# A change to a kernel

A Trainium2 kernel in raw Bass. Each change is traced through the code before it is run; then its result is given, and at the end why.

## The inputs

From the reference program:

~~~python
kernel_name = 'mk_adaln_d2_jaxref_r4_17a8da'
~~~

The reference program's inputs, by name, type and shape:

~~~text
L0_attn_x: float32 [4, 1024, 256]
L0_attn_Wq: float32 [256, 256]
L0_attn_bq: float32 [256]
L0_attn_Wk: float32 [256, 256]
L0_attn_bk: float32 [256]
L0_attn_Wv: float32 [256, 256]
L0_attn_bv: float32 [256]
L0_attn_Wo: float32 [256, 256]
L0_attn_bo: float32 [256]
L0_ffn_gamma_light: float32 [256]
L0_ffn_wq_light: float32 [256, 512]
L0_ffn_wkv_light: float32 [256, 1024]
L0_ffn_wo_light: float32 [512, 256]
L0_ffn_q_routing_token: float32 [256]
L0_ffn_kv_routing_token: float32 [256]
L0_ffn_gamma_heavy: float32 [256]
L0_ffn_wq_heavy: float32 [256, 512]
L0_ffn_wkv_heavy: float32 [1024, 256]
L0_ffn_wo_heavy: float32 [512, 256]
L0_c: float32 [4, 256]
L0_wmod: float32 [256, 1536]
L1_attn_time_decay: float32 [256]
L1_attn_time_mix_k: float32 [256]
L1_attn_time_mix_v: float32 [256]
L1_attn_time_mix_r: float32 [256]
L1_attn_Wk: float32 [256, 256]
L1_attn_Wv: float32 [256, 256]
L1_attn_Wr: float32 [256, 256]
L1_attn_Wo: float32 [256, 256]
L1_ffn_wqkv: float32 [2, 256, 1536]
L1_ffn_q_scale: float32 [2, 64]
L1_ffn_k_scale: float32 [2, 64]
L1_ffn_wo: float32 [2, 512, 256]
L1_ffn_ln_g: float32 [2, 256]
L1_ffn_ln_b: float32 [2, 256]
L1_ffn_w1: float32 [2, 256, 1364]
L1_ffn_b1: float32 [2, 1364]
L1_ffn_w2: float32 [2, 682, 256]
L1_ffn_b2: float32 [2, 256]
L1_c: float32 [4, 256]
L1_wmod: float32 [256, 1536]
~~~

## The kernel

This version passes the check below. Parts that the changes do not touch are left out, as marked.

~~~python
from contextlib import ExitStack
import numpy as np
import concourse.bass as bass
from concourse import mybir
F32 = mybir.dt.float32
BF16 = mybir.dt.bfloat16
I32 = mybir.dt.int32
ACT = mybir.ActivationFunctionType
ALU = mybir.AluOpType
AX_X = mybir.AxisListType.X
P = 128
B, T, D = 4, 1024, 256
DK = D // P
TP = T + 1
NB = 512
NBLK = T // NB
WIN = 128
NW = T // WIN
A_H, A_HD = 16, 16
A_G = 4
HEADS, DH = 8, 64
HID = HEADS * DH
HM = HID // P
NQ, NKV, FETCH = 256, 512, 9.0 / 8.0
# ... lines 25 to 28 left out
LN_EXP = "natural_log_exp_and_others"
LN_EPS = 1e-5
NORM2_MIN = 1e-24
LN2 = float(np.log(2.0))
LN_SHIFT = 20
ONE = 1
def upto(i, per, k):
    return i * per + k
class Chain:
    def __init__(self, eng, sem, i, per):
        self.eng, self.sem, self.i, self.per, self.n = eng, sem, i, per, 0
# ... lines 40 to 47 left out
        self.nc, self.ctx, self.tag, self.sems = nc, ctx, tag, []
    def sb(self, name, shape, dt=F32):
        return self.ctx.enter_context(self.nc.sbuf_tensor(f"{self.tag}_{name}", shape, dt))
    def ps(self, name, shape=(P, 512), dt=F32):
        return self.ctx.enter_context(self.nc.psum_tensor(f"{self.tag}_{name}", list(shape), dt))
    def sem(self, name):
        if not self.sems:
            self.ctx.callback(self.clear)
        self.sems.append(self.nc.alloc_semaphore(f"{self.tag}_{name}"))
        self.nc.sync.sem_inc(self.sems[-1], ONE)
        return self.sems[-1]
# ... lines 59 to 61 left out
def col(b, off, n):
    return bass.ds(b * TP + 1 + off, n)
# ... lines 64 to 72 left out
        s_load, s_exp, s_c, s_mm, s_v, s_zero = (s.sem(x) for x in ("load", "exp", "c", "mm", "v", "zero"))
        MOD = g["MOD"]
# ... lines 75 to 130 left out
        xc, sq, h, hs = (s.sb(n, [P, DK, NB]) for n in ("xc", "sq", "h", "hs"))
        lv, rs, l2, r2 = (s.sb(n, [P, NB]) for n in ("lv", "rs", "l2", "r2"))
        p_mean, p_var, p_nn = s.ps("p_mean"), s.ps("p_var"), s.ps("p_nn")
        s_mean, s_xc, s_sq, s_var, s_rs, s_v, s_a, s_h = (
            s.sem(x) for x in ("mean", "xc", "sq", "var", "rs", "v", "a", "h"))
        s_h2, s_nn, s_n2, s_r2, s_rt, s_st, s_out, s_load, s_y = (
            s.sem(x) for x in ("h2", "nn", "n2", "r2_", "rt", "st", "out", "load", "y"))
        MOD, X, Y = g["MOD"], g["X"], g["Y"]
# ... lines 139 to 234 left out
def split_stage(nc, g, d):
    with ExitStack() as ctx:
        s = Scope(nc, ctx, "sp")
        wqk = s.sb("wqk", [P, DK, 4, P])
        wv = s.sb("wv", [P, DK, D])
        bqk, bv = s.sb("bqk", [P, 4]), s.sb("bv", [P, D])
        xc, sq, hn = (s.sb(n, [P, DK, NB]) for n in ("xc", "sq", "hn"))
        lv, rs = s.sb("lv", [P, NB]), s.sb("rs", [P, NB])
# ... lines 243 to 247 left out
        p_v = [s.ps(f"p_v{k}") for k in range(2)]
# ... lines 249 to 251 left out
        X, MOD = g["X"], g["MOD"]
# ... lines 253 to 257 left out
        with nc.Block() as block:
# ... lines 259 to 332 left out
            def _(dve):
                dve.wait_ge(s_load, ONE + 64)
                dve.wait_ge(s_ini, ONE + 2)
                for b, c, i in blocks(dve):
# ... lines 337 to 342 left out
                    dve.wait_ge(s_rs, ONE + i + 1)
                    for k in range(DK):
                        link(dve.tensor_tensor(xc[:, k, :], xc[:, k, :], rs[:, :], ALU.mult))
                    dve.wait_ge(s_pv, ONE + 2 * i)
# ... lines 347 to 352 left out
                    for x in range(4):
                        dve.wait_ge(s_px, ONE + upto(i, 4, x + 1))
                        dve.tensor_scalar(f[:, x, :], p_x[x][:, :], bqk[:, x:x + 1], float(A_HD) ** -0.5 if x < 2 else 1.0,
                                          ALU.add, ALU.mult).then_inc(s_fe, 1)
                    dve.wait_ge(s_out, ONE + 16 * 28 * i)
                    for n in range(2):
                        dve.wait_ge(s_pv, ONE + upto(i, 2, n + 1))
                        for q in range(2):
                            ins = dve.tensor_tensor(v[:, 2 * n + q, :, 0:A_HD],
                                                    p_v[n][:, q * D:(q + 1) * D].rearrange("p (h e) -> p h e", e=A_HD),
                                                    bv[:, :].rearrange("p (h e) -> p h e", e=A_HD), ALU.add)
                        ins.then_inc(s_ve, 1)
                    dve.wait_ge(s_c1, ONE + i + 1)
                    dve.wait_ge(s_fe, ONE + 4 * i + 4)
                    dve.wait_ge(s_r2, ONE + i)
# ... lines 368 to 374 stand in the diff
    steps = [(n, kt) for n in range(2) for kt in range(4 * n + 4)]
    units = [(t, c, j) for t in range(NT) for c in range(t // 4 + 1) for j in range(4)]
    NS, NU = 4 * len(steps), len(units)
    PER_STEP = -(-NU // (len(steps) - 2))
    with ExitStack() as ctx:
        s = Scope(nc, ctx, "ca")
# ... lines 381 to 383 left out
        mp, nm, m_r = s.sb("mp", [P, NT, 2, 4]), s.sb("nm", [P, NT, 4]), s.sb("m_r", [P, NT, 4])
        n3 = s.sb("n3", [P, NT, 4, 32], BF16)
        mt = s.sb("mt", [P, T], BF16)
        pt = s.sb("pt", [P, 2, 4, 512])
        osb, rden = s.sb("osb", [P, 2, 512]), s.sb("rden", [P, 2, 512])
        mqk, mkq, idb = (s.sb(n, [P, P], BF16) for n in ("mqk", "mkq", "idb"))
        den = s.sb("den", [P, P])
        p_1 = [s.ps(f"p_1{n}") for n in range(2)]
        p_s = [s.ps(f"p_s{n}") for n in range(4)]
        p_o, p_m = s.ps("p_o"), s.ps("p_m")
        names = "load ini lda ldb ldc s1 mxa mxb dv mt me md st ex pv oe dn rd on".split()
        (s_load, s_ini, s_lda, s_ldb, s_ldc, s_s1, s_mxa, s_mxb, s_dv, s_mt, s_me, s_md, s_st, s_ex, s_pv, s_oe, s_dn, s_rd,
         s_on) = (s.sem(x) for x in names)
        s_ld = (s_lda, s_ldb, s_ldc)
        s_mx = (s_mxa, s_mxb)
# ... lines 399 to 405 left out
        with nc.Block() as block:
            @block.sync
            def _(sp):
                for dst, name in ((mqk, "mqk"), (mkq, "mkq"), (idb, "idb"), (den, "den")):
                    sp.dma_start(dst[:, :], d[name]).then_inc(s_load, 16)
                def load(r, u):
# ... lines 412 to 418 left out
                def maxima(r, u):
                    sp.wait_ge(s_me, ONE + r + 1)
                    for j in range(4):
                        sp.dma_start(qs[u][R0:R0 + 3, j, :], mt[32 * j:32 * j + 3, :]).then_inc(s_md, 16)
# ... lines 423 to 425 left out
                def body(r, u):
                    sp.wait_ge(s_pv, ONE + NS * r)
                    load(r + 2, (u + 2) % RING)
                    maxima(r + 1, (u + 1) % RING)
# ... lines 430 to 440 left out
            def _(pool):
# ... lines 442 to 446 left out
                def body(r, i, u, more):
                    for n in range(2):
                        pool.wait_ge(s_rd, ONE + upto(r, 2, n + 1))
                        pool.wait_ge(s_oe, ONE + upto(r, 2, n + 1))
                        pool.tensor_tensor(OA[:, bass.ds(r, 1), n * 512:(n + 1) * 512], osb[:, n:n + 1, :], rden[:, n:n + 1, :],
                                           ALU.mult).then_inc(s_on, 1)
                rounds(pool, body)
            @block.tensor
            def _(pe):
# ... lines 456 to 475 left out
                def scores(r, u, st):
                    n, kt = steps[st]
                    c0 = max(0, kt * P - n * 512)
                    diag = kt * P >= n * 512
                    for j in range(4):
                        pe.wait_ge(s_ex, ONE + upto(r, NS, max(0, 4 * st - 3 + j)))
                        ins = pe.matmul(p_s[j][:, c0:512], ks[u][0:R0 + 3, j, kt * P:(kt + 1) * P],
                                        qs[u][0:R0 + 3, j, n * 512 + c0:(n + 1) * 512], start=True, stop=not diag)
                        if diag:
                            ins = pe.matmul(p_s[j][:, c0:c0 + P], idb[:, :], mkq[:, :], start=False, stop=True)
                        ins.then_inc(s_st, 1)
                def values(r, u, st):
                    n, kt = steps[st]
                    c0 = max(0, kt * P - n * 512)
                    for j in range(4):
                        if j == 0 and kt == 0:
                            pe.wait_ge(s_oe, ONE + upto(r, 2, n))
                        pe.wait_ge(s_ex, ONE + upto(r, NS, 4 * st + j + 1))
                        pe.matmul(p_o[32 * j:32 * j + 32, c0:512], vg[u][:, kt, j, :], pt[:, st % 2, j, c0:512],
                                  start=(kt == 0), stop=(kt == 4 * n + 3), tile_position=(0, 32 * j)).then_inc(s_pv, 1)
                def denominators(r, n):
                    pe.wait_ge(s_oe, ONE + upto(r, 2, n + 1))
# ... lines 498 to 501 left out
                def body(r, i, u, more):
                    pe.wait_ge(s_md, ONE + 64 * (r + 1))
                    done = 0
                    for st in range(len(steps)):
                        scores(r, u, st)
                        if more:
                            upper = min(NU, PER_STEP * (st + 1))
                            for n in range(done, upper):
                                first_pass(r + 1, i + (u + 1) // RING, (u + 1) % RING, n)
                            done = upper
                        if st:
                            values(r, u, st - 1)
                        if st == 6:
                            pe.wait_ge(s_me, ONE + r + 1)
                            pe.wait_ge(s_rd, ONE + 2 * r)
                            denominators(r, 0)
                    values(r, u, len(steps) - 1)
                    pe.wait_ge(s_rd, ONE + 2 * r + 1)
                    if more:
                        turn_maxima(r + 1)
                        pe.wait_ge(s_me, ONE + r + 2)
                    denominators(r, 1)
# ... lines 524 to 530 stand in the diff
                        for j in range(4):
                            act.wait_ge(s_st, ONE + upto(r, NS, 4 * st + j + 1))
                            act.wait_ge(s_pv, ONE + upto(r, NS, max(0, 4 * st - 7 + j)))
                            act.activation(pt[:, st % 2, j, c0:512], p_s[j][:, c0:512], ACT.Exp).then_inc(s_ex, 1)
                rounds(act, body)
            @block.vector
            def _(dve):
                dve.wait_ge(s_ini, ONE + 2 + RING)
                def maximum(r, n):
# ... lines 540 to 542 left out
                    dve.tensor_reduce(mp[:, t, c, j:j + 1], p_1[n % 2][:, 0:c1 - c0], AX_X, ALU.max).then_inc(s_mx[n % 2], 1)
# ... lines 544 to 570 left out
                def body(r, i, u, more):
                    done = 0
                    for st in range(len(steps)):
                        if more:
                            upper = min(NU, PER_STEP * (st + 1))
                            for n in range(done, upper):
                                maximum(r + 1, n)
                            done = upper
                        if st == 4:
                            copy_sums(r, 0)
                        if st == 6:
                            reciprocals(r, 0)
                        if st == len(steps) - 2 and more:
                            split_maxima(r + 1)
                    copy_sums(r, 1)
                    if more:
                        copy_turned(r + 1)
                    reciprocals(r, 1)
                rounds(dve, body)
    with ExitStack() as ctx:
        s = Scope(nc, ctx, "co")
        wo = s.sb("wo", [P, A_G, D])
        bo = s.sb("bo", [P, DK])
        t_ = s.sb("t", [P, DK, NB])
        p_w = [s.ps(f"p_w{k}") for k in range(DK)]
        s_load, s_mm, s_t, s_x = (s.sem(x) for x in ("load", "mm", "t_", "x"))
        X, MOD = g["X"], g["MOD"]
# ... lines 598 to 632 left out
def routing_stage(nc, g, d):
    with ExitStack() as ctx:
        s = Scope(nc, ctx, "ro")
        CH = T // 16
        S, t, e, sc, gt, eq, cs, sel, f, one = (s.sb(n, [P, CH]) for n in "S t e sc gt eq cs sel f one".split())
# ... lines 638 to 640 left out
        mx, u, nm, sm, L, Tt, C, cnt, tk, need = (s.sb(n, [P, 1]) for n in "mx u nm sm L Tt C cnt tk need".split())
        row, row8, rowr = s.sb("row", [1, P]), s.sb("row8", [1, 8]), s.sb("rowr", [1, P])
        slots, fs = s.sb("slots", [8, T]), s.sb("fs", [8, T])
        p_row, p_one, p_t = s.ps("p_row"), s.ps("p_one"), s.ps("p_t")
# ... lines 645 to 648 left out
        with nc.Block() as block:
# ... lines 650 to 704 left out
            def _(dve):
# ... lines 706 to 726 left out
                with dve.Fori(0, NBITS) as i:
# ... lines 728 to 730 left out
                    dve.tensor_scalar(gt[:, :], sc[:, :], C[:, :], 0.0, ALU.is_ge, ALU.add,
                                      accum_out=cnt[:, :]).then_inc(s_bv, 1)
# ... lines 733 to 754 left out
                dve.tensor_tensor(f[:, :], f[:, :], sc[:, :], ALU.add).then_inc(s_fin, 1)
                dve.wait_ge(s_tr, ONE + 1)
                dve.tensor_copy(g["SLOT"][:, :], p_t[:, 0:64]).then_inc(s_low, 1)
                dve.tensor_copy(g["FAC"][:, :], p_t[:, 64:128]).then_inc(s_low, 1)
def window_stage(nc, g, d, tag, local, layer=0):
    with ExitStack() as ctx:
        s = Scope(nc, ctx, tag)
# ... lines 762 to 782 stand in the diff
            mask = s.sb("mask", [P, 5, KW], BF16)
            idb = s.sb("idb", [P, P], BF16)
# ... lines 785 to 802 stand in the diff
                src = d["local"][layer] if local else d["light"]
                for dst, name in ((wq, "wq"), (wk, "wk"), (wv, "wv"), (wo, "wo")):
                    sp.dma_start(dst[:, :, :], src[name].rearrange("(k p) n -> p k n", p=P)).then_inc(s_load, 16)
                sp.dma_start(gam[:, :], src["gam"]).then_inc(s_load, 16)
                if local:
                    sp.dma_start(mask[:, :, :], d["mask"]).then_inc(s_load, 16)
                    sp.dma_start(idb[:, :], d["idb"]).then_inc(s_load, 16)
                    sp.dma_start(tab[:, :, :], d["tab"]).then_inc(s_load, 16)
# ... lines 811 to 995 stand in the diff
        NTL = T // P
        wq, wk, wv = (s.sb(n, [P, DK, HID]) for n in ("wq", "wk", "wv"))
        wo = s.sb("wo", [P, HM, D])
        gam = s.sb("gam", [P, DK])
# ... lines 1000 to 1006 left out
        pr, pt = s.sb("pr", [P, 2, NKV]), s.sb("pt", [P, 2, NKV])
        nm, sm = s.sb("nm", [P, 2]), s.sb("sm", [P, 2])
        os_ = s.sb("os", [P, 2, HM, P])
        rt = s.sb("rt", [P, 2, D])
        sb_, fb = s.sb("sb", [P, T]), s.sb("fb", [P, T])
# ... lines 1012 to 1014 left out
        ps, p_t, p_o, p_f = [s.ps(f"ps{i}") for i in range(2)], s.ps("p_t"), s.ps("p_o"), s.ps("p_f")
        names = "load in tr te oh ga ge f fe pj pe sc mx ex rs pr tp tc o oe r re st x out".split()
        (s_load, s_in, s_tr, s_te, s_oh, s_ga, s_ge, s_f, s_fe, s_pj, s_pe, s_sc, s_mx, s_ex, s_rs, s_pr,
         s_tp, s_tc, s_o, s_oe, s_r, s_re, s_st, s_x, s_out) = (s.sem(x) for x in names)
        X, Y, MOD, SLOT, FAC = g["X"], g["Y"], g["MOD"], g["SLOT"], g["FAC"]
# ... lines 1020 to 1207 left out
        wv, wr, wo = (s.sb(n, [P, DK, D]) for n in ("wv", "wr", "wo"))
        pv = s.sb("pv", [P, 3, DK])
# ... lines 1210 to 1214 left out
        p_v, p_r, p_w = ([s.ps(f"{n}{k}") for k in range(DK)] for n in ("p_v", "p_r", "p_w"))
        names = "load ini d om scan t in v r ve re w oo x".split()
        s_load, s_ini, s_d, s_om, s_scan, s_t, s_in, s_v, s_r, s_ve, s_re, s_w, s_oo, s_x = (s.sem(x) for x in names)
        X, Y, MOD = g["X"], g["Y"], g["MOD"]
# ... lines 1219 to 1308 left out
        xc, sq, hn = (s.sb(n, [P, DK, NB]) for n in ("xc", "sq", "hn"))
        lv, rs = s.sb("lv", [P, NB]), s.sb("rs", [P, NB])
# ... lines 1311 to 1314 left out
        p_w = [s.ps(f"p_w{k}") for k in range(DK)]
        names = "load mean xc sq var rs a v hn a_ ge hh w y".split()
        s_load, s_mean, s_xc, s_sq, s_var, s_rs, s_l, s_v, s_hn, s_a, s_ge, s_hh, s_w, s_y = (s.sem("s" + x) for x in names)
        Y, Z = g["Y"], g["Z"]
# ... lines 1319 to 1394 left out
def output_stage(nc, g, d, out, last=True):
    with ExitStack() as ctx:
        s = Scope(nc, ctx, "out")
        s_x, s_out = s.sem("x"), s.sem("o")
        X, Y, MOD = g["X"], g["Y"], g["MOD"]
        with nc.Block() as block:
# ... lines 1401 to 1411 left out
            def _(sp):
                with sp.Fori(0, B) as b:
                    for k in range(DK):
                        sp.wait_ge(s_x, ONE + upto(b, DK, k + 1))
                        sp.dma_start(out[k * P:(k + 1) * P, bass.ds(b * T, T)], X[:, k, bass.ds(b * T, T)]).then_inc(s_out, 16)
                sp.wait_ge(s_out, ONE + 16 * B * DK)
def build(nc, d, out, stages=99, dump=None):
    with ExitStack() as ctx:
        g = {}
        def keep(name, shape, dt=F32):
            g[name] = ctx.enter_context(nc.sbuf_tensor(f"g_{name}", shape, dt))
# ... lines 1423 to 1427 left out
        for name in ("ones", "ident", "blk64", "rot64"):
            keep(name, [P, P])
        for name in ("s_dram", "slot_dram", "f_dram"):
            g[name] = nc.dram_tensor(name, [2 * B, T], F32, kind="Internal").ap()
        g["part_dram"] = nc.dram_tensor("part_dram", [3, 2, B * A_G, 64, T], BF16, kind="Internal").ap()
        g["v_dram"] = nc.dram_tensor("v_dram", [B * A_G, T // P, P, P], F32, kind="Internal").ap()
        modulation_stage(nc, g, d)
        if stages >= 1:
            with ExitStack() as c1:
# ... lines 1437 to 1443 stand in the diff
            routing_stage(nc, g, d)
            window_stage(nc, g, d, "li", False)
        if stages >= 3:
            routed_stage(nc, g, d)
        if stages >= 4:
# ... lines 1449 to 1455 stand in the diff
                window_stage(nc, g, d, f"lo{layer}", True, layer)
                mlp_stage(nc, g, d, f"ml{layer}", layer)
        output_stage(nc, g, d, out, last=stages >= 5)
def zero_columns(nc, g, name):
    with ExitStack() as ctx:
        s_zero = Scope(nc, ctx, "zc" + name).sem("zero")
        with nc.Block() as block:
            @block.gpsimd
# ... lines 1464 to 1470 stand in the diff
    i = np.arange(P)
    c = {"ones": np.full((P, P), 1.0 / D, np.float32), "ident": np.eye(P, dtype=np.float32)}
    c["blk64"] = (i[:, None] // 64 == i[None, :] // 64).astype(np.float32)
    rot = np.zeros((P, P), np.float32)
    for p in range(P):
        rot[p + 32 if p % 64 < 32 else p - 32, p] = -1.0 if p % 64 < 32 else 1.0
    c["rot64"] = rot
# ... lines 1478 to 1504 left out
    sc = (base[None, :] ** power[:, None]).astype(np.float32)
    sc = np.concatenate([sc, sc], -1)
# ... lines 1507 to 1578 left out
~~~

## The check

Each version is built for the chip and then run in the instruction-level simulator with its race detector on. The run must end, and the outputs must be finite and agree with the reference within bounds. A version can fail by a data race, a semaphore race, a deadlock, NaN or inf, wrong values, a read of memory that it has not written, or a refusal by the build. The simulator fills memory that was never written with NaN and refuses most reads of bytes that still belong to an earlier tile.

## Change 1, to the kernel above

~~~diff
--- before.py
+++ after.py
@@ -368,7 +368,7 @@
                     dve.wait_ge(s_c2, ONE + i)
                     dve.tensor_tensor(r1[:, :, :], f[:, :, :], part[:, 0, :, :], ALU.subtract).then_inc(s_r1, 1)
 def causal_stage(nc, g, d):
-    QP, KP = (0, 0, 1, 0, 1, 2), (0, 1, 0, 2, 1, 0)
+    QP, KP = (2, 1, 0, 1, 0, 0), (0, 1, 2, 0, 1, 0)
     R0 = 6 * A_HD
     NR, RING = B * A_G, 3
     NT = T // P
@@ -524,7 +524,7 @@
                 rounds(pe, body)
             @block.scalar
             def _(act):
-                act.preload_act_table_set(LN_EXP)
+                act.preload_act_table_set("exp_and_others")
                 def body(r, i, u, more):
                     for st, (n, kt) in enumerate(steps):
                         c0 = max(0, kt * P - n * 512)
@@ -762,21 +762,23 @@
         KW = 2 * WIN if local else WIN
         RN = 2 if local else 1
         MH = HM // RN
+        NJ, NE = 2 * RN, 2 * RN * MH
         wq, wk, wv = (s.sb(n, [P, DK, HID]) for n in ("wq", "wk", "wv"))
         wo = s.sb("wo", [P, HM, D])
         gx = s.sb("gx", [P, DK, WIN])
-        qt = s.sb("qt", [P, HM, WIN])
+        qt = s.sb("qt", [P, 2, HM, WIN])
         kt = s.sb("kt", [P, HM, 2, WIN])
         v = s.sb("v", [P, 2, HID])
-        pr = s.sb("pr", [P, 2, MH, KW])
+        pr = s.sb("pr", [P, 2, 2, MH, KW])
         pt = s.sb("pt", [P, 2, 512])
         os_ = s.sb("os", [P, HM, WIN])
-        nm, sm = s.sb("nm", [P, 2, MH]), s.sb("sm", [P, 2, MH])
-        p_p, p_v, p_t, p_o = s.ps("p_p"), s.ps("p_v"), s.ps("p_t"), s.ps("p_o")
+        nm, sm = s.sb("nm", [P, 2, 2, MH]), s.sb("sm", [P, 2, 2, MH])
+        p_q, p_v, p_t, p_o = s.ps("p_q"), s.ps("p_v"), s.ps("p_t"), s.ps("p_o")
         p_s = [s.ps(f"p_s{e}") for e in range(2)]
-        names = "load ini gx pq pk pv qe ke ve sc mx ex rs pr tr te o oe wo out ss ro sq x1 n a rt rn".split()
-        (s_load, s_ini, s_gx, s_pq, s_pk, s_pv, s_qe, s_ke, s_ve, s_sc, s_mx, s_ex, s_rs, s_pr, s_tr, s_te,
-         s_o, s_oe, s_wo, s_out, s_ss, s_ro, s_sq, s_x1, s_n, s_a, s_rt, s_rn) = (s.sem(x) for x in names)
+        names = "load ini gx pq pk pv qe ke ve sc mx ex rs pr tr tea teb o oe wo out ss ro sq x1 n rn a rt ad".split()
+        (s_load, s_ini, s_gx, s_pq, s_pk, s_pv, s_qe, s_ke, s_ve, s_sc, s_mx, s_ex, s_rs, s_pr, s_tr, s_tea, s_teb,
+         s_o, s_oe, s_wo, s_out, s_ss, s_ro, s_sq, s_x1, s_n, s_rn, s_a, s_rt, s_ad) = (s.sem(x) for x in names)
+        s_te = (s_tea, s_teb)
         X, Y, Z, MOD = g["X"], g["Y"], g.get("Z"), g["MOD"]
         if local:
             gam = s.sb("gam", [P, 2])
@@ -785,18 +787,25 @@
             tab = s.sb("tab", [P, 4, T])
             sq, xe, n2, ta, tb = (s.sb(n, [P, 2, 512]) for n in ("sq", "xe", "n2", "ta", "tb"))
             p_ss, p_ro = s.ps("p_ss"), s.ps("p_ro")
-            loads = ((wq, "lwq"), (wk, "lwk"), (wv, "lwv"))
+            p_k, p_w, p_tt = p_q, p_v, (p_t, p_t)
             NLOAD = 8
         else:
             gam = s.sb("gam", [P, DK])
+            p_k, p_w = s.ps("p_k"), p_v
+            p_tt = (p_t, s.ps("p_t2"))
             NLOAD = 5
-        def windows(eng):
+        def windows(eng, body):
+            last = NW // 2 - 1
             with eng.Fori(0, B) as b:
-                with eng.Fori(0, NW // 2) as c:
-                    for u in range(2):
-                        yield b, c, u, b * NW + c * 2 + u
-        def off(c, u):
-            return c * 2 * WIN + u * WIN
+                with eng.Fori(0, last) as c:
+                    body((b, c, 0), b * NW + c * 2, (b, c, 1))
+                    body((b, c, 1), b * NW + c * 2 + 1, (b, c + 1, 0))
+                body((b, last, 0), b * NW + NW - 2, (b, last, 1))
+                body((b, last, 1), b * NW + NW - 1, (b + 1, 0, 0))
+        def off(w):
+            return w[1] * 2 * WIN + w[2] * WIN
+        def halves(t):
+            return t.rearrange("p (m n) -> p m n", m=HM)
         with nc.Block() as block:
             @block.sync
             def _(sp):
@@ -811,185 +820,312 @@
             @block.gpsimd
             def _(pool):
                 pool.wait_ge(s_load, ONE + 16 * NLOAD)
-                pool.memset(kt[:, :, :, :], 0.0).then_inc(s_ini, 1)
+                for buf in (kt, qt):
+                    pool.memset(buf[:, :, :, :], 0.0).then_inc(s_ini, 1)
                 pool.memset(v[:, :, :], 0.0).then_inc(s_ini, 1)
-                pool.wait_ge(s_ini, ONE + 2)
-                for b, c, u, i in windows(pool):
+                pool.wait_ge(s_ini, ONE + 3)
+                def prepare(w, i):
+                    b = w[0]
                     pool.wait_ge(s_pv, ONE + i)
                     for k in range(DK):
                         if local:
-                            ins = pool.tensor_copy(gx[:, k, :], Y[:, k, col(b, off(c, u) - k, WIN)])
+                            ins = pool.tensor_copy(gx[:, k, :], Y[:, k, col(b, off(w) - k, WIN)])
                         else:
-                            ins = pool.tensor_tensor(gx[:, k, :], Y[:, k, col(b, off(c, u), WIN)],
+                            ins = pool.tensor_tensor(gx[:, k, :], Y[:, k, col(b, off(w), WIN)],
                                                      gam[:, k:k + 1].to_broadcast([P, WIN]), ALU.mult)
                     ins.then_inc(s_gx, 1)
                     if local:
                         for x in range(2):
                             pool.wait_ge(s_x1, ONE + upto(i, 2, x + 1))
-                            pool.wait_ge(s_rt, ONE + upto(i, 2, x))
-                            t_ = tab[:, 2 * x:2 * x + 1, bass.ds(c * 2 * WIN + u * WIN, WIN)].to_broadcast([P, HM, WIN])
-                            pool.tensor_tensor(ta[:, x].rearrange("p (m n) -> p m n", m=HM),
-                                               xe[:, x].rearrange("p (m n) -> p m n", m=HM), t_, ALU.mult).then_inc(s_a, 1)
+                            pool.wait_ge(s_ad, ONE + upto(i, 2, x))
+                            t_ = tab[:, 2 * x:2 * x + 1, bass.ds(off(w), WIN)].to_broadcast([P, HM, WIN])
+                            pool.tensor_tensor(halves(ta[:, x]), halves(xe[:, x]), t_, ALU.mult).then_inc(s_a, 1)
+                            pool.wait_ge(s_a, ONE + upto(i, 2, x + 1))
+                            pool.wait_ge(s_rt, ONE + upto(i, 2, x + 1))
+                            pool.wait_ge(s_qe if x == 0 else s_ke, ONE + i)
+                            pool.tensor_tensor(tb[:, x, :], tb[:, x, :], ta[:, x, :], ALU.add).then_inc(s_ad, 1)
+                prepare((0, 0, 0), 0)
+                windows(pool, lambda w, i, nxt: prepare(nxt, i + 1))
             @block.tensor
             def _(pe):
                 pe.wait_ge(s_load, ONE + 16 * NLOAD)
-                pe.wait_ge(s_ini, ONE + 2)
-                for b, c, u, i in windows(pe):
+                pe.wait_ge(s_ini, ONE + 3)
+                def project_q(i):
                     pe.wait_ge(s_gx, ONE + i + 1)
-                    for x, (w, sem) in enumerate(((wq, s_pq), (wk, s_pk))):
-                        pe.wait_ge(s_ke if x == 0 else s_qe, ONE + i + x)
-                        for m in range(HM):
-                            for k in range(DK):
-                                ins = pe.matmul(p_p[:, m * WIN:(m + 1) * WIN], w[:, k, m * P:(m + 1) * P], gx[:, k, :],
-                                                start=(k == 0), stop=(k == DK - 1))
-                        ins.then_inc(sem, 1)
-                        if local:
-                            pe.wait_ge(s_sq, ONE + upto(i, 2, x + 1))
-                            pe.matmul(p_ss[:, :], g["blk64"][:, :], sq[:, x, :], start=True, stop=True).then_inc(s_ss, 1)
-                            pe.wait_ge(s_x1, ONE + upto(i, 2, x + 1))
-                            pe.matmul(p_ro[:, :], g["rot64"][:, :], xe[:, x, :], start=True, stop=True).then_inc(s_ro, 1)
-                    pe.wait_ge(s_out, ONE + i)
+                    pe.wait_ge(s_x1 if local else s_qe, ONE + (2 * i if local else i))
+                    for m in range(HM):
+                        for k in range(DK):
+                            ins = pe.matmul(p_q[:, m * WIN:(m + 1) * WIN], wq[:, k, m * P:(m + 1) * P], gx[:, k, :],
+                                            start=(k == 0), stop=(k == DK - 1))
+                    ins.then_inc(s_pq, 1)
+                def project_k(i):
+                    pe.wait_ge(s_x1 if local else s_ke, ONE + (2 * i + 1 if local else i))
+                    for m in range(HM):
+                        for k in range(DK):
+                            ins = pe.matmul(p_k[:, m * WIN:(m + 1) * WIN], wk[:, k, m * P:(m + 1) * P], gx[:, k, :],
+                                            start=(k == 0), stop=(k == DK - 1))
+                    ins.then_inc(s_pk, 1)
+                def project_v(i, older=True):
+                    pe.wait_ge(s_out, ONE + (i - 1 if older else 0))
                     for k in range(DK):
                         ins = pe.matmul(p_v[:, :], gx[:, k, :], wv[:, k, :], start=(k == 0), stop=(k == DK - 1))
                     ins.then_inc(s_pv, 1)
-                    pe.wait_ge(s_qe, ONE + i + 1)
-                    pe.wait_ge(s_ke, ONE + i + 1)
-                    for r in range(RN):
-                        for e in range(2):
-                            pe.wait_ge(s_ex, ONE + upto(i, 8, 8 // RN * r))
-                            rows = slice(64 * e, 64 * e + 64)
-                            for mi in range(MH):
-                                m = r * MH + mi
-                                out = p_s[e][:, mi * KW:(mi + 1) * KW]
-                                if local:
-                                    mk = mask[:, bass.ds(c, 1), :] if u == 0 else mask[:, 4, :]
-                                    pe.matmul(out, idb[:, :], mk, start=True, stop=False)
-                                    ins = pe.matmul(out, qt[rows, m, :], kt[rows, m, :, :], start=False, stop=True)
-                                else:
-                                    ins = pe.matmul(out, qt[rows, m, :], kt[rows, m, 0, :], start=True, stop=True)
-                            ins.then_inc(s_sc, 1)
-                        for e in range(2):
-                            j = 2 * r + e
-                            pe.wait_ge(s_pr, ONE + upto(i, 2 * RN, j + 1))
-                            pe.wait_ge(s_te, ONE + upto(i, 2 * RN, j))
-                            flat = pr[:, e, :, :].rearrange("p m n -> p (m n)")
-                            for x in range(4):
-                                ins = pe.transpose(p_t[:, x * P:(x + 1) * P], flat[:, x * P:(x + 1) * P], g["ident"][:, :])
-                            ins.then_inc(s_tr, 1)
-                            pe.wait_ge(s_te, ONE + upto(i, 2 * RN, j + 1))
-                            if j == 0:
-                                pe.wait_ge(s_ve, ONE + i + 1)
-                                pe.wait_ge(s_oe, ONE + i)
-                            for mi in range(MH):
-                                m = r * MH + mi
-                                h = 2 * m + e
-                                for x in range(KW // P):
-                                    ins = pe.matmul(p_o[64 * e:64 * e + 64, m * WIN:(m + 1) * WIN],
-                                                    v[:, x, h * DH:(h + 1) * DH],
-                                                    pt[:, j % 2, (mi * (KW // P) + x) * P:(mi * (KW // P) + x + 1) * P],
-                                                    start=(x == 0), stop=(x == KW // P - 1), tile_position=(0, 64 * e))
-                            ins.then_inc(s_o, 1)
+                def squares(i, x):
+                    pe.wait_ge(s_sq, ONE + upto(i, 2, x + 1))
+                    pe.wait_ge(s_n, ONE + upto(i, 2, x))
+                    pe.matmul(p_ss[:, :], g["blk64"][:, :], sq[:, x, :], start=True, stop=True).then_inc(s_ss, 1)
+                def turn(i, x):
+                    pe.wait_ge(s_x1, ONE + upto(i, 2, x + 1))
+                    pe.wait_ge(s_rt, ONE + upto(i, 2, x))
+                    pe.matmul(p_ro[:, :], g["rot64"][:, :], xe[:, x, :], start=True, stop=True).then_inc(s_ro, 1)
+                def scores(w, i, r):
+                    if r == 0:
+                        pe.wait_ge(s_qe, ONE + i + 1)
+                        pe.wait_ge(s_ke, ONE + i + 1)
+                    for e in range(2):
+                        pe.wait_ge(s_ex, ONE + upto(i, NE, ((r - 1) * 2 + e + 1) * MH if r else 0))
+                        for mi in range(MH):
+                            m = r * MH + mi
+                            out = p_s[e][:, mi * KW:(mi + 1) * KW]
+                            if local:
+                                mk = mask[:, 4, :] if w[2] else mask[:, w[1], :] if isinstance(w[1], int) else mask[:, bass.ds(w[1], 1), :]
+                                pe.matmul(out, idb[:, :], mk, start=True, stop=False)
+                                ins = pe.matmul(out, qt[:, e, m, :], kt[:, m, :, :], start=False, stop=True)
+                            else:
+                                ins = pe.matmul(out, qt[:, e, m, :], kt[:, m, 0, :], start=True, stop=True)
+                        ins.then_inc(s_sc, 1)
+                def transposes(i, j):
+                    r, e = j // 2, j % 2
+                    pe.wait_ge(s_pr, ONE + upto(i, NJ, j + 1))
+                    if local:
+                        pe.wait_ge(s_te[1 - e], ONE + upto(i, RN, (j + 1) // 2))
+                    else:
+                        pe.wait_ge(s_te[e], ONE + i)
+                    flat = pr[:, r, e, :, :].rearrange("p m n -> p (m n)")
+                    for x in range(4):
+                        ins = pe.transpose(p_tt[e][:, x * P:(x + 1) * P], flat[:, x * P:(x + 1) * P], g["ident"][:, :])
+                    ins.then_inc(s_tr, 1)
+                def values(w, i, j):
+                    r, e = j // 2, j % 2
+                    pe.wait_ge(s_te[e], ONE + upto(i, RN, r + 1))
+                    if j == 0:
+                        pe.wait_ge(s_ve, ONE + i + 1)
+                        pe.wait_ge(s_oe, ONE + i)
+                    for mi in range(MH):
+                        m = r * MH + mi
+                        h = 2 * m + e
+                        for x in range(KW // P):
+                            ins = pe.matmul(p_o[64 * e:64 * e + 64, m * WIN:(m + 1) * WIN],
+                                            v[:, x if local else w[2], h * DH:(h + 1) * DH],
+                                            pt[:, e, (mi * (KW // P) + x) * P:(mi * (KW // P) + x + 1) * P],
+                                            start=(x == 0), stop=(x == KW // P - 1), tile_position=(0, 64 * e))
+                    ins.then_inc(s_o, 1)
+                def output(i):
                     pe.wait_ge(s_oe, ONE + i + 1)
+                    pe.wait_ge(s_ve, ONE + i + 2)
                     for n in range(DK):
                         for k in range(HM):
-                            ins = pe.matmul(p_v[:, n * WIN:(n + 1) * WIN], wo[:, k, n * P:(n + 1) * P], os_[:, k, :],
+                            ins = pe.matmul(p_w[:, n * WIN:(n + 1) * WIN], wo[:, k, n * P:(n + 1) * P], os_[:, k, :],
                                             start=(k == 0), stop=(k == HM - 1))
                     ins.then_inc(s_wo, 1)
+                def body(w, i, nxt):
+                    n = i + 1
+                    project_q(n)
+                    if local:
+                        scores(w, i, 1)
+                        transposes(i, 0)
+                        squares(n, 0)
+                        project_k(n)
+                        values(w, i, 0)
+                        transposes(i, 1)
+                        turn(n, 0)
+                        squares(n, 1)
+                        values(w, i, 1)
+                        transposes(i, 2)
+                        turn(n, 1)
+                        values(w, i, 2)
+                        transposes(i, 3)
+                        project_v(n)
+                        values(w, i, 3)
+                    else:
+                        project_k(n)
+                        project_v(n)
+                        for j in range(2):
+                            transposes(i, j)
+                        for j in range(2):
+                            values(w, i, j)
+                    scores(nxt, n, 0)
+                    output(i)
+                project_q(0)
+                if local:
+                    squares(0, 0)
+                    turn(0, 0)
+                project_k(0)
+                if local:
+                    squares(0, 1)
+                    turn(0, 1)
+                project_v(0, older=False)
+                scores((0, 0, 0), 0, 0)
+                windows(pe, body)
             @block.scalar
             def _(act):
-                act.preload_act_table_set(LN_EXP)
+                act.preload_act_table_set(LN_EXP if local else "exp_and_others")
                 act.wait_ge(s_load, ONE + 16 * NLOAD)
-                act.wait_ge(s_ini, ONE + 2)
-                for b, c, u, i in windows(act):
-                    slot = u if local else 0
+                act.wait_ge(s_ini, ONE + 3)
+                def square(i, x):
+                    act.wait_ge(s_pq if x == 0 else s_pk, ONE + i + 1)
+                    act.wait_ge(s_ss, ONE + 2 * i)
+                    act.activation(sq[:, x, :], (p_q, p_k)[x][:, :], ACT.Square).then_inc(s_sq, 1)
+                def scaled(i, x):
+                    act.wait_ge(s_ad, ONE + 2 * i)
+                    act.wait_ge(s_ro, ONE + 2 * i)
+                    act.activation(xe[:, x, :], (p_q, p_k)[x][:, :], ACT.Copy, scale=gam[:, x:x + 1]).then_inc(s_x1, 1)
+                def roots(i, x):
+                    act.wait_ge(s_n, ONE + upto(i, 2, x + 1))
+                    act.activation(n2[:, x, :], n2[:, x, :], ACT.Ln, scale=float(2 ** LN_SHIFT)).then_inc(s_rn, 1)
+                    act.wait_ge(s_rn, ONE + upto(i, 4, 2 * x + 1))
+                    act.activation(n2[:, x, :], n2[:, x, :], ACT.Exp, scale=-0.5, bias=g["bias"][:, 1:2]).then_inc(s_rn, 1)
+                def queries(i):
+                    act.wait_ge(s_pq, ONE + i + 1)
+                    act.wait_ge(s_sc, ONE + NJ * i)
+                    for e in range(2):
+                        rows = slice(64 * e, 64 * e + 64)
+                        ins = act.activation(qt[rows, e, :, :].rearrange("p m n -> p (m n)"), p_q[rows, :], ACT.Copy,
+                                             scale=float(DH) ** -0.5)
+                    ins.then_inc(s_qe, 1)
+                def value_copy(w, i):
+                    act.wait_ge(s_pv, ONE + i + 1)
+                    act.wait_ge(s_o, ONE + NJ * i)
+                    act.activation(v[:, w[2], :], p_v[:, :], ACT.Copy).then_inc(s_ve, 1)
+                def exps(i, r, e):
+                    j = 2 * r + e
+                    act.wait_ge(s_mx, ONE + upto(i, NJ, j + 1))
+                    act.wait_ge(s_tr, ONE + NJ * i)
+                    for mi in range(MH):
+                        act.activation(pr[:, r, e, mi, :], p_s[e][:, mi * KW:(mi + 1) * KW], ACT.Exp,
+                                       bias=nm[:, r, e, mi:mi + 1], accum_out=sm[:, r, e, mi:mi + 1]).then_inc(s_ex, 1)
+                def turned(i, j):
+                    act.wait_ge(s_tr, ONE + upto(i, NJ, j + 1))
+                    act.wait_ge(s_o, ONE + upto(i, NJ, max(0, j - 1)))
+                    act.activation(pt[:, 1, :], p_tt[1][:, :], ACT.Copy).then_inc(s_te[1], 1)
+                def body(w, i, nxt):
+                    n = i + 1
+                    exps(i, 0, 0)
+                    exps(i, 0, 1)
                     if local:
-                        for x in range(2):
-                            act.wait_ge(s_pq if x == 0 else s_pk, ONE + i + 1)
-                            act.wait_ge(s_ss, ONE + upto(i, 2, x))
-                            act.activation(sq[:, x, :], p_p[:, :], ACT.Square).then_inc(s_sq, 1)
-                            act.wait_ge(s_a, ONE + upto(i, 2, x))
-                            act.activation(xe[:, x, :], p_p[:, :], ACT.Copy, scale=gam[:, x:x + 1]).then_inc(s_x1, 1)
-                            act.wait_ge(s_n, ONE + upto(i, 2, x + 1))
-                            act.activation(n2[:, x, :], n2[:, x, :], ACT.Ln, scale=float(2 ** LN_SHIFT)).then_inc(s_rn, 1)
-                            act.wait_ge(s_rn, ONE + upto(i, 4, 2 * x + 1))
-                            act.activation(n2[:, x, :], n2[:, x, :], ACT.Exp, scale=-0.5,
-                                           bias=g["bias"][:, 2 - x:3 - x]).then_inc(s_rn, 1)
+                        square(n, 0)
+                        scaled(n, 0)
+                        exps(i, 1, 0)
+                        exps(i, 1, 1)
+                        square(n, 1)
+                        turned(i, 1)
+                        scaled(n, 1)
+                        roots(n, 0)
+                        roots(n, 1)
+                        turned(i, 3)
                     else:
-                        act.wait_ge(s_pq, ONE + i + 1)
-                        act.wait_ge(s_sc, ONE + 2 * RN * i)
-                        act.activation(qt[:, :, :].rearrange("p m n -> p (m n)"), p_p[:, :], ACT.Copy,
-                                       scale=float(DH) ** -0.5).then_inc(s_qe, 1)
-                    act.wait_ge(s_pv, ONE + i + 1)
-                    act.wait_ge(s_o, ONE + 2 * RN * i)
-                    act.activation(v[:, slot, :], p_v[:, :], ACT.Copy).then_inc(s_ve, 1)
-                    for r in range(RN):
-                        for e in range(2):
-                            j = 2 * r + e
-                            act.wait_ge(s_mx, ONE + upto(i, 2 * RN, j + 1))
-                            act.wait_ge(s_tr, ONE + (upto(i, 2 * RN, max(j - 1, 0)) if j < 2 else upto(i, 2 * RN, j - 1)))
-                            for mi in range(MH):
-                                act.activation(pr[:, e, mi, :], p_s[e][:, mi * KW:(mi + 1) * KW], ACT.Exp,
-                                               bias=nm[:, e, mi:mi + 1], accum_out=sm[:, e, mi:mi + 1]).then_inc(s_ex, 1)
-                    act.wait_ge(s_o, ONE + upto(i, 2 * RN, 2 * RN))
+                        queries(n)
+                        turned(i, 1)
+                    act.wait_ge(s_o, ONE + upto(i, NJ, NJ))
                     act.wait_ge(s_wo, ONE + i)
                     act.activation(os_[:, :, :].rearrange("p m n -> p (m n)"), p_o[:, :], ACT.Copy).then_inc(s_oe, 1)
+                    value_copy(nxt, n)
+                if local:
+                    for x in range(2):
+                        square(0, x)
+                        scaled(0, x)
+                        roots(0, x)
+                else:
+                    queries(0)
+                value_copy((0, 0, 0), 0)
+                windows(act, body)
             @block.vector
             def _(dve):
                 dve.wait_ge(s_load, ONE + 16 * NLOAD)
-                dve.wait_ge(s_ini, ONE + 2)
-                for b, c, u, i in windows(dve):
-                    slot = u if local else 0
-                    if local:
-                        for x in range(2):
-                            dve.wait_ge(s_ss, ONE + upto(i, 2, x + 1))
-                            dve.tensor_scalar(n2[:, x, :], p_ss[:, :], NORM2_MIN, None, ALU.max).then_inc(s_n, 1)
-                            dve.wait_ge(s_ro, ONE + upto(i, 2, x + 1))
-                            t_ = tab[:, 2 * x + 1:2 * x + 2, bass.ds(c * 2 * WIN + u * WIN, WIN)].to_broadcast([P, HM, WIN])
-                            dve.tensor_tensor(tb[:, x].rearrange("p (m n) -> p m n", m=HM),
-                                              p_ro[:, :].rearrange("p (m n) -> p m n", m=HM), t_, ALU.mult).then_inc(s_rt, 1)
-                            dve.wait_ge(s_rt, ONE + upto(i, 2, x + 1))
-                            dve.wait_ge(s_a, ONE + upto(i, 2, x + 1))
-                            dve.tensor_tensor(tb[:, x, :], tb[:, x, :], ta[:, x, :], ALU.add).then_inc(s_rs, 1)
-                            dve.wait_ge(s_rs, ONE + upto(i, 2 + 2 * RN, x + 1))
-                            dve.wait_ge(s_rn, ONE + upto(i, 4, 2 * x + 2))
-                            dst = qt[:, :, :] if x == 0 else kt[:, :, slot, :]
-                            dve.tensor_tensor(dst, tb[:, x].rearrange("p (m n) -> p m n", m=HM),
-                                              n2[:, x].rearrange("p (m n) -> p m n", m=HM),
-                                              ALU.mult).then_inc(s_qe if x == 0 else s_ke, 1)
+                dve.wait_ge(s_ini, ONE + 3)
+                def norms(i, x):
+                    dve.wait_ge(s_ss, ONE + upto(i, 2, x + 1))
+                    dve.wait_ge(s_qe if x == 0 else s_ke, ONE + i)
+                    dve.tensor_scalar(n2[:, x, :], p_ss[:, :], NORM2_MIN, None, ALU.max).then_inc(s_n, 1)
+                def rotated(w, i, x):
+                    dve.wait_ge(s_ro, ONE + upto(i, 2, x + 1))
+                    dve.wait_ge(s_qe if x == 0 else s_ke, ONE + i)
+                    t_ = tab[:, 2 * x + 1:2 * x + 2, bass.ds(off(w), WIN)].to_broadcast([P, HM, WIN])
+                    dve.tensor_tensor(halves(tb[:, x]), halves(p_ro[:, :]), t_, ALU.mult).then_inc(s_rt, 1)
+                def finish(w, i, x):
+                    dve.wait_ge(s_ad, ONE + upto(i, 2, x + 1))
+                    dve.wait_ge(s_rn, ONE + upto(i, 4, 2 * x + 2))
+                    dve.wait_ge(s_sc, ONE + NJ * i)
+                    if x == 0:
+                        for e in range(2):
+                            rows = slice(64 * e, 64 * e + 64)
+                            ins = dve.scalar_tensor_tensor(qt[rows, e, :, :], halves(tb[rows, 0]), 8.0, halves(n2[rows, 0]),
+                                                           ALU.mult, ALU.mult)
+                        ins.then_inc(s_qe, 1)
                     else:
-                        dve.wait_ge(s_pk, ONE + i + 1)
-                        dve.wait_ge(s_sc, ONE + 2 * RN * i)
-                        dve.tensor_copy(kt[:, :, 0, :], p_p[:, :].rearrange("p (m n) -> p m n", m=HM)).then_inc(s_ke, 1)
-                    for r in range(RN):
-                        for e in range(2):
-                            j = 2 * r + e
-                            dve.wait_ge(s_sc, ONE + upto(i, 2 * RN, j + 1))
-                            dve.wait_ge(s_ex, ONE + upto(i, 8, max(0, (j - 1) * MH)))
-                            dve.tensor_reduce(nm[:, e, :], p_s[e][:, :].rearrange("p (m n) -> p m n", m=MH), AX_X,
-                                              ALU.max, negate=True).then_inc(s_mx, 1)
-                        for e in range(2):
-                            j = 2 * r + e
-                            dve.wait_ge(s_ex, ONE + upto(i, 8, (j + 1) * MH))
-                            dve.reciprocal(sm[:, e, :], sm[:, e, :]).then_inc(s_rs, 1)
-                            dve.wait_ge(s_rs, ONE + (upto(i, (2 if local else 0) + 2 * RN, (2 if local else 0) + j + 1)))
-                            dve.tensor_tensor(pr[:, e, :, :], pr[:, e, :, :],
-                                              sm[:, e, :].rearrange("p (m o) -> p m o", o=1).to_broadcast([P, MH, KW]),
-                                              ALU.mult).then_inc(s_pr, 1)
-                        for e in range(2):
-                            j = 2 * r + e
-                            dve.wait_ge(s_tr, ONE + upto(i, 2 * RN, j + 1))
-                            dve.wait_ge(s_o, ONE + upto(i, 2 * RN, max(0, j - 1)))
-                            dve.tensor_copy(pt[:, j % 2, :], p_t[:, :]).then_inc(s_te, 1)
+                        dve.tensor_tensor(kt[:, :, w[2], :], halves(tb[:, 1]), halves(n2[:, 1]), ALU.mult).then_inc(s_ke, 1)
+                def keys(i):
+                    dve.wait_ge(s_pk, ONE + i + 1)
+                    dve.wait_ge(s_sc, ONE + NJ * i)
+                    dve.tensor_copy(kt[:, :, 0, :], halves(p_k[:, :])).then_inc(s_ke, 1)
+                def maxima(i, r):
+                    for e in range(2):
+                        dve.wait_ge(s_sc, ONE + upto(i, NJ, 2 * r + e + 1))
+                        dve.tensor_reduce(nm[:, r, e, :], p_s[e][:, :].rearrange("p (m n) -> p m n", m=MH), AX_X,
+                                          ALU.max, negate=True).then_inc(s_mx, 1)
+                def normalise(i, r):
+                    for e in range(2):
+                        j = 2 * r + e
+                        dve.wait_ge(s_ex, ONE + upto(i, NE, (j + 1) * MH))
+                        dve.reciprocal(sm[:, r, e, :], sm[:, r, e, :]).then_inc(s_rs, 1)
+                        dve.wait_ge(s_rs, ONE + upto(i, NJ, j + 1))
+                        dve.tensor_tensor(pr[:, r, e, :, :], pr[:, r, e, :, :],
+                                          sm[:, r, e, :].rearrange("p (m o) -> p m o", o=1).to_broadcast([P, MH, KW]),
+                                          ALU.mult).then_inc(s_pr, 1)
+                def turned(i, j):
+                    dve.wait_ge(s_tr, ONE + upto(i, NJ, j + 1))
+                    dve.wait_ge(s_o, ONE + upto(i, NJ, max(0, j - 1)))
+                    dve.tensor_copy(pt[:, 0, :], p_tt[0][:, :]).then_inc(s_te[0], 1)
+                def add(w, i):
+                    b = w[0]
                     dve.wait_ge(s_wo, ONE + i + 1)
                     if local:
-                        dve.tensor_tensor(Z[:, :, col(b, off(c, u), WIN)], Y[:, :, col(b, off(c, u), WIN)],
-                                          p_v[:, 0:DK * WIN].rearrange("p (n t) -> p n t", n=DK), ALU.add).then_inc(s_out, 1)
+                        dve.tensor_tensor(Z[:, :, col(b, off(w), WIN)], Y[:, :, col(b, off(w), WIN)],
+                                          p_w[:, 0:DK * WIN].rearrange("p (n t) -> p n t", n=DK), ALU.add).then_inc(s_out, 1)
                     else:
                         for n in range(DK):
-                            x = X[:, n, bass.ds(b * T + off(c, u), WIN)]
-                            ins = dve.scalar_tensor_tensor(x, p_v[:, n * WIN:(n + 1) * WIN], MOD[:, 0, bass.ds(b, 1), 10 + n],
+                            x = X[:, n, bass.ds(b * T + off(w), WIN)]
+                            ins = dve.scalar_tensor_tensor(x, p_w[:, n * WIN:(n + 1) * WIN], MOD[:, 0, bass.ds(b, 1), 10 + n],
                                                            x, ALU.mult, ALU.add)
                         ins.then_inc(s_out, 1)
+                def body(w, i, nxt):
+                    n = i + 1
+                    normalise(i, 0)
+                    if local:
+                        maxima(i, 1)
+                        turned(i, 0)
+                        norms(n, 0)
+                        normalise(i, 1)
+                        rotated(nxt, n, 0)
+                        norms(n, 1)
+                        turned(i, 2)
+                        rotated(nxt, n, 1)
+                        finish(nxt, n, 0)
+                        finish(nxt, n, 1)
+                    else:
+                        keys(n)
+                        turned(i, 0)
+                    maxima(n, 0)
+                    add(w, i)
+                if local:
+                    for x in range(2):
+                        norms(0, x)
+                        rotated((0, 0, 0), 0, x)
+                        finish((0, 0, 0), 0, x)
+                else:
+                    keys(0)
+                maxima(0, 0)
+                windows(dve, body)
 def routed_stage(nc, g, d):
     with ExitStack() as ctx:
         s = Scope(nc, ctx, "rt")
@@ -1437,7 +1573,7 @@
                 g["OA"] = c1.enter_context(nc.sbuf_tensor("g_OA", [P, A_G * B, T], F32))
                 split_stage(nc, g, d)
                 causal_stage(nc, g, d)
-        keep("Y", [P, DK, B * TP])
+        keep("Y", [P, DK, B * TP + WIN + 1])
         zero_columns(nc, g, "Y")
         if stages >= 2:
             norm_stage(nc, g, d, "n1", 0, 1, route=True)
@@ -1449,7 +1585,7 @@
             norm_stage(nc, g, d, "n2", 1, 0)
             mixing_stage(nc, g, d)
         if stages >= 5:
-            g["Z"] = ctx.enter_context(nc.sbuf_tensor("g_Z2", [P, DK, B * TP], F32))
+            g["Z"] = ctx.enter_context(nc.sbuf_tensor("g_Z2", [P, DK, B * TP + WIN + 1], F32))
             zero_columns(nc, g, "Z")
             norm_stage(nc, g, d, "n3", 1, 1)
             for layer in range(2):
@@ -1464,7 +1600,8 @@
             def _(pool):
                 for b in range(B):
                     pool.memset(g[name][:, :, b * TP:b * TP + 1], 0.0).then_inc(s_zero, 1)
-                pool.wait_ge(s_zero, ONE + B)
+                pool.memset(g[name][:, :, B * TP:], 0.0).then_inc(s_zero, 1)
+                pool.wait_ge(s_zero, ONE + B + 1)
 def constants():
     def bf(v):
         return (np.ascontiguousarray(v, np.float32).view(np.uint32) >> 16).astype(np.uint16)
~~~

### Trace

1. The diff, in order.
- `QP, KP` in `causal_stage` are permuted, and its table preload becomes `"exp_and_others"`.
- `window_stage` gets two-half `qt`, `pr`/`nm`/`sm` indexed by r, PSUM `p_q`/`p_k`/`p_w`/`p_tt`, semaphores tea, teb and ad, and a peeled `windows`.
- Pool, PE, ACT and DVE run one window ahead.
- `Y` and `Z` grow by `WIN + 1` columns, and `zero_columns` fills them.

2. Do the permuted pairs drop a product? Old pairs are 00, 01, 10, 02, 11, 20. New pairs are 20, 11, 02, 10, 01, 00. The set is the same with small terms first. The printed `scores` contracts all of `0:R0 + 3`, so its sum is unchanged. The operands of `first_pass` are left out.

3. Does the smaller table lack a function? The printed causal activation is Exp, and the light window uses Exp and Copy. The Trainium skill's ScalarE page puts exp as anchor of that set and copy in every set. The local window keeps `LN_EXP` for its Ln. Closed for the printed lines; other stages' preloads are left out.

4. Names and banks. The names string and the tuple both hold 30 entries in the same order. Local banks are p_q, p_v, p_t, p_o, p_s0, p_s1, p_ss and p_ro: 8. Light has p_q, p_v, p_t, p_o, p_s0, p_s1, p_k and p_t2: 8. Both fit.

5. Window range: NW=8, last=3. Fori c=0..2 gives windows 0..5, then the peeled 6 and 7. The final `nxt` is `(b + 1, 0, 0)`, so b=3 reads `col(4, 0, 128)` = 4101..4228. The new width is 4100+129=4229. With k=1 the local read starts at 4100. `memset(g[name][:, :, B * TP:], 0.0)` covers 4100..4228, so these bytes are written and in bounds. Zero input gives a zero square sum, and `NORM2_MIN` keeps Ln finite. `mask` is indexed 0, 3, ds(c, 1) or ds(c+1, 1), all at most 3, plus 4 for the odd window.

6. Do counts cross different engines? `s_te` is split: tea from DVE, teb from ACT. Above `ONE`, `s_ad`, `s_a` and `s_gx` come from Pool alone. `s_rs` is now only `normalise`, so `upto(i, NJ, j + 1)` matches. `s_ini` gets kt, qt and v: 3, and Pool, PE, ACT and DVE each wait for 3. `s_zero` gets B+1 from one engine. Above `ONE`, no wait has two sources.

7. Local prologue. PE project_q(0), then squares(0,0) needs s_sq 1 from ACT square(0,0). scaled(0,0) waits for zero counts and gives s_x1=1, which frees turn(0,0) and project_k(0). DVE norms(0,0) gives s_n=1 for ACT roots. rotated gives s_rt=1, Pool's add gives s_ad=1, and finish(0,0) gives s_qe=1. x=1 repeats this. project_v(0) waits for s_out 0, and scores(0) waits for s_ex 0. It completes.

8. Local trip i=0, n=1, for deadlock.
- project_q(1) needs s_x1 2 and s_gx 2; Pool needs s_pv 1. Met.
- scores r=1 needs s_ex 2 and 4, from exps(0,0,·). maxima(0,0) came earlier.
- transposes(0,0) needs s_pr 1. squares(1,0) needs s_sq 3; ACT reaches square(1,0) right after exps(0,0,1). project_k(1) needs s_x1 3.
- values 0 needs tea 1; DVE turned(0,0) follows normalise(0,0) and maxima(0,1), both enabled.
- squares(1,1) needs s_sq 4: ACT passes exps(0,1,·), since maxima(0,1) is done. It needs s_n 3, which norms(1,0) gives before normalise(0,1).
- values 1 needs teb 1, from ACT turned(0,1).
- turn(1,1) needs s_x1 4 and s_rt 3; rotated(1,0) needs s_ro 3, already issued. values 2 needs tea 2; norms(1,1) before it needs s_ss 4, issued.
- values 3 needs teb 2; ACT's roots first need s_n 3 and 4. Met.
- scores(1,0) needs s_qe 2 and s_ke 2. finish needs s_ad 3 and 4 and s_rn 6 and 8; nothing there waits on a later PE step.
- output(0) needs s_ve 2 and s_oe 1; ACT copies p_o after s_o 4. DVE's add follows maxima(1,0), as PE's output follows scores(1,0).
A general i adds the same multiples, and the last trip has real producers for n=32. No cycle.

9. Reuse of buffers, local.
- `p_t`: j=0 waits teb 2i, j=1 tea 2i+1, j=2 teb 2i+1, j=3 tea 2i+2. Each is the preceding reader, so ACT and DVE never share the bank at once.
- `p_v`: project_v(n) waits s_out i, after add(i-1) read it; output(i) waits s_ve i+2, after value_copy(n).
- `p_q`: project_k waits scaled(n,0), and the next project_q waits scaled(n,1).
- `pt` half 0 at j=2 waits s_o 4i+1, and half 1 at j=3 waits 4i+2. Both are the prior readers.
- `kt` and `qt` wait s_sc 4n. `v` waits s_o 4n.
- `xe` waits s_ad 2n and s_ro 2n, covering both readers. `tb` and `n2` wait for the previous s_qe or s_ke.
All close.

10. Are `nm`, `sm` and `pr` overwritten early? exps(n,0,e) waits s_tr 4n, after transposes that waited s_pr, after normalise read sm. maxima(n,0) waits for scores(n,0), which waited s_ex 8n, so old nm was read. Closed.

11. Light trip i. project_q waits s_qe i+1 after queries(i), project_k waits s_ke, and both transposes have own banks with waits s_te[e] ≥ i. MH=4 and NE=8 match four exps per e. `v[:, w[2]]` is written and read under the same slot. scores(n) needs queries(n) and keys(n), which wait only s_pq/s_pk and s_sc 2n. Closed.

12. Full-row scores. qt half e holds only rows 64e..64e+63 and zeros elsewhere from the memset, so contracting 128 rows gives the same head's product. The copies keep the partition start, and the finish inputs share start partition 0 or 64, so no quadrant mismatch. Pool's new add is on SBUF alone.

13. Query scale. The bias was column `2 - x`; it becomes column 1 for both, with 8.0 in finish. Column 1 was the unit case for keys, with LN_SHIFT undone. Whether column 2 carried ln 8 is left out. A factor of 8 = sqrt(64) fits a cosine score.

14. Space. qt +2 KiB, pr +4 KiB, Y and Z +1032 B each. The printed local tiles come near 82 KiB, with X, Y and Z near 100 KiB; the total over all globals cannot be formed but has room under 208 KiB.

15. The riskiest new access is the prefetch past the last batch, closed by `pool.memset(g[name][:, :, B * TP:], 0.0)`. Next is the shared `p_t`, closed by `pe.wait_ge(s_te[1 - e], ...)`. What remains is the unseen bias column and `first_pass`. A pass is forecast.

Verdict before the run: it passes the check (chance of passing: 80 in 100).

### Result

The version failed with a data race.

~~~text
PsumBankConflict: PSUM bank conflict (core 0): PE WRITE(li_p_v) and the earlier Activation READ(li_p_v) both use PSUM bank 1, partitions 0-31, and nothing orders them: the earlier instruction is Activation instruction #983 and engine PE is only synchronized with Activation instructions through #982.
Prior Instruction I-6289 : ACT Activation wait:S[li_o]>=1 out=[dt.float32@li_v_set:[[1024, 128], [1, 512]]] in=[dt.float32@li_p_v_set:[[512, 128], [1, 512]], 0, 1, 0] func=ActivationFunctionType.Copy  update:S[li_ve]++1
Current Instruction I-5968 :  PE Matmult wait:S[li_out]>=R[PE_tmp_5965] out=[dt.float32@li_p_v_set:[[512, 128], [1, 512]]] in=[dt.float32@li_wv_set:[[1024, 128], [1, 512]], dt.float32@li_gx_set:[[256, 128], [1, 128]]] start_tensor_calc=True stop_tensor_calc=False tile_size=(128, 128) tile_position=(0, 0) 
~~~

## Trying a fix

In light window `li`, PE's write of `p_v` is unordered against Activation #983, the copy of `p_v` into `v` waiting `li_o>=1`. That is the prologue's `value_copy((0, 0, 0), 0)`: `s_o` at `ONE + 0`. In the first `body`, `project_v(1)` waits `s_out` for `ONE + 0`, already true. `project_q(1)` and `project_k(1)` wait only for `s_qe` and `s_ke`, and `values` takes `s_ve` too late. From window 2 on, the previous `output` waited `s_ve` for `ONE + i + 2`. Locally, `values(w, i, 0)` precedes `project_v(n)`. The light order in `body` exposed the gap. `project_v(i)` must count the copies of all earlier windows: `s_ve` at `ONE + i`. Waiting there covers both modes and leaves the order intact. The other printed PSUM reuses have their reader waits.

~~~diff
--- before.py
+++ after.py
@@ -868,4 +868,5 @@
                 def project_v(i, older=True):
                     pe.wait_ge(s_out, ONE + (i - 1 if older else 0))
+                    pe.wait_ge(s_ve, ONE + i)
                     for k in range(DK):
                         ins = pe.matmul(p_v[:, :], gx[:, k, :], wv[:, k, :], start=(k == 0), stop=(k == DK - 1))
~~~

For window 1 the new wait needs one copy, which depends only on `project_v(0)` and prologue work, so it cannot close a cycle. Later windows already have this count through `output`, and window 0 needs none. Increment `i + 1` follows the new matmul, so it cannot race with the wait. No space is added. The local stage runs after `li` and may still hide a fault, with the bias column and `first_pass` unseen. Chance of passing: 85 in 100.

The patched version passed the check.

The run confirms that the added `s_ve` wait removes the conflict, and this check found no second fault; the patched version was not run on a chip. It cures the fault. The only order it adds is the missing one, the copy of window 0 before light `project_v(1)`; elsewhere the count already held. The same wait before `project_v(n)` in the light branch would do. "wait only for `s_qe` and `s_ke`" omits `pe.wait_ge(s_gx, ONE + i + 1)`, which does not cover the copy.

## Why change 1 failed

Within one `nc.Block`, a PSUM bank may be rewritten in a quadrant only once the wait chain of the writing engine covers every earlier read of that bank and quadrant by another engine. The former kernel waited for `s_out` at `ONE + i`, and the add behind that count followed values which had waited for `s_ve`.

The ordering is missing in the code, so a chip is exposed too. The Trainium skill's PSUM page says a TensorE write that meets a ScalarE read of one bank and quadrant at the same time raises `PSUM_COLLISION`, and that the colliding read mostly gets wrong data. No run here shows whether the two overlap in time on a chip.

The trace in hindsight. Step 11 went wrong. It closed the light trip on `s_qe`, `s_ke`, `s_te` and the `v` slot, and never visited `p_v` there. Step 9 treated `p_v` under the local path only, with "project_v(n) waits s_out i" and "output(i) waits s_ve i+2". Both counts are right, but they leave out the trip in which no `output` has yet run.

Step 7 hand-ran only the local prologue. Listing PE's waits before the light `project_v(1)`, `s_gx` among them, beside ACT's `queries(0)` and `value_copy((0, 0, 0), 0)` would have shown the gap. Step 15 named the shared `p_t` and the tail columns as the risks, both of which close. The unseen bias column and `first_pass`, which it left open, gave no failure in the patched version.

To carry over. When a software pipeline weakens a reuse wait by one trip (`i` to `i - 1`), check the first trip in every branch order: an earlier reader covered in steady state by a later stage's wait may have no cover before that stage has run once.
